# A change to a kernel

A Trainium2 kernel in raw Bass. Each change is traced through the code before it is run; then its result is given, and at the end why.

## The inputs

The reference program's inputs, by name, type and shape:

~~~text
x: float32 [8, 256, 128]
cond_1024: float32 [8, 128]
mask_Bx1x1xS_ff0: float32 [8, 1, 1, 256]
L0_cond_router_W: float32 [256, 8]
L0_cond_router_bias: float32 [8]
L0_cond_w1: float32 [128, 256]
L0_cond_w3: float32 [128, 256]
L0_cond_w2: float32 [256, 128]
L0_cond_W1e: float32 [8, 128, 128]
L0_cond_W2e: float32 [8, 128, 128]
L1_cond_W_router: float32 [8, 256]
L1_cond_router_bias: float32 [8]
L1_cond_s_w1: float32 [2, 256, 128]
L1_cond_s_w3: float32 [2, 256, 128]
L1_cond_s_w2: float32 [2, 128, 256]
L1_cond_r_w1: float32 [8, 128, 128]
L1_cond_r_w2: float32 [8, 128, 128]
L2_cond_W: float32 [128, 256]
L2_cond_b: float32 [128]
L2_cond_alpha: float32 [128]
L3_cond_c_attn_w: float32 [128, 384]
L3_cond_c_attn_b: float32 [384]
L3_cond_c_proj_w: float32 [128, 128]
L3_cond_c_proj_b: float32 [128]
L3_cond_uk_w: float32 [128, 128]
L3_cond_uk_b: float32 [128]
L3_cond_uv_w: float32 [128, 128]
L3_cond_uv_b: float32 [128]
~~~

## The kernel

This version passes the check below. Parts that the changes do not touch are left out, as marked.

~~~python
from contextlib import ExitStack
import numpy as np
import concourse.bass as bass
from concourse import mybir
F32 = mybir.dt.float32
BF16 = mybir.dt.bfloat16
F16 = mybir.dt.float16
U32 = mybir.dt.uint32
ACT = mybir.ActivationFunctionType
ALU = mybir.AluOpType
AX = mybir.AxisListType
P = 128
B, T, D = 8, 256, 128
E = 8
H, HD = 16, 8
G, J = 4, 4
HP = 32
SHARED = (2, 4)
SHARED_SCALE = (0.5 / 3.0, 0.5 / 8.0)
GATE_SCALE = (1.0 / 3.0, 1.0 / 4.0)
CHUNKS = (16, 16, 32, 32, 32, 32, 32, 32, 32)
STARTS = tuple(sum(CHUNKS[:i]) for i in range(len(CHUNKS)))
NC = len(CHUNKS)
QT = 128
NEG = -1.0e5
SC = float(1.0 / np.sqrt(HD))
EPS = 1e-9
XP = 32
ZR = 128
NHT, NHB, NHG = 3, 8, 4
NPT = 6
CAPS = {"before": (1000, 1000, 1000), "in": (900, 560, 760), "behind": (1800, 1050, 1500)}
def columns(*parts):
    at, out = 0, {}
    for *name, width in parts:
        out[name[0] if len(name) == 1 else tuple(name)] = (at, width)
        at += width
    return out, at
SMALL, N_SMALL = columns(("cond", P), ("wrx0", E), ("wrt0", E), ("wrx1", E), ("wrt1", E), ("rb0", E), ("rb1", E),
                         ("alpha", 1), ("b2", 1), ("ident", P), ("iota", E), ("selc", E))
UP, N_UP = columns(("w1", 0, 256), ("w3", 0, 256), ("e1", 0, E * P), ("w1", 1, 512), ("w3", 1, 512), ("e1", 1, E * P))
DOWN, N_DOWN = columns(("w2", 0, 256), ("e2", 0, E * P), ("w2", 1, 512), ("e2", 1, E * P))
PIECES = ((0, 0, 512), (0, 512, 1536), (1, 1536, 2560), (1, 2560, 3584))
WS = 256.0
GS = 256.0
REC, N_REC = columns(("wh", P), ("wz", P))
ATT, N_ATT = columns(("wq", G * P), ("wk", G * P), ("wv", P), ("wp", P), ("uk", G * P), ("uv", P), ("qb", G), ("kb", G),
                     ("ukb", G), ("pb", 1), ("uvb", 1), ("vb", P), ("causal", P), ("hm", J), ("hx", J), ("sq", 1), ("mq", 1),
                     ("sk", 1), ("mk", 1), ("hmk", G * H), ("hexp", P), ("maskt", B * 2))
def plan():
    units = []
    def add(key, pe, act, dve, bank, *needs):
        units.append((key, pe, act, dve, bank, needs))
    mm4 = lambda n: 4 * n / 2.4
# ... lines 55 to 57 left out
    for c in range(NC):
# ... lines 59 to 95 left out
        add(("C", c), mm4(n) + 3 * n / 2.4, 0, 0, False, (("YE", c, 1), "dve", "pe"))
        if c == 2:
            add(("IK",), 600, 0, 2500, True, (("C", 1), "pe", "pe"))
    for t in range(T // QT):
# ... lines 100 to 102 left out
        for h in range(2):
            for g in range(G):
                add(("K", t, g, h), 860, 960, 640, True, (("STEP", QT * t + 64 * h + 63), "pool", "pe"), (("IK",), "dve", "act"))
        for h in range(2):
            for g in range(G):
                add(("Q", t, g, h), 860, 960, 1400, True, (("STEP", QT * t + 64 * h + 63), "pool", "pe"), (("IK",), "dve", "act"),
                    *([(("S", t - 1, B - 1, G - 1, t - 1), "pe", "dve")] if t else []))
        prev = []
        for b in range(B):
            n_a = 4 if t == 0 else 8
            for a in range(n_a):
                add(("A", t, b, a), 430, 0, 660, True, (("K", t, G - 1, 1), "dve", "pe"), (("Q", t, G - 1, 1), "dve", "pe"))
            add(("MX", t, b), 220, 0, 320, True, (("A", t, b, n_a - 1), "dve", "dve"), (("Q", t, G - 1, 1), "dve", "pe"))
        for q in range(2):
            add(("IM", t, q), 1100, 500, 0, True, *[(("MX", t, b), "dve", "pe") for b in range(4 * q, 4 * q + 4)])
            add(("ID", t, q), 860, 0, 1300, True, (("IM", t, q), "act", "pe"))
        for b in range(B):
            for g in range(G):
                for kb in range(t + 1):
                    add(("S", t, b, g, kb), 440, 500, 0, True, (("MX", t, b), "dve", "pe"))
                    add(("AV", t, b, g, kb), 430, 0, 0, False, (("S", t, b, g, kb), "act", "pe"),
                        *([(("X", t, b - 1 - t), "dve", "pe")] if b > t else [(("X", t - 1, B - 1), "dve", "pe")] if t else []))
            add(("X", t, b), 0, 0, 2500, False, (("AV", t, b, G - 1, t), "pe", "dve"), (("ID", t, b // 4), "dve", "dve"))
        for q in range(2):
            add(("O", t, q), 860, 0, 700, True, *[(("X", t, b), "dve", "pe") for b in range(4 * q, 4 * q + 4)])
# ... lines 128 to 130 left out
    slot_of, step_slot, order = {}, {}, []
    bank_of, before, user, last_use = {}, {}, [None] * (NHT + 1), [0] * (NHT + 1)
# ... lines 133 to 136 left out
    while left or step < T:
# ... lines 138 to 146 left out
        for u in list(left):
# ... lines 148 to 174 left out
            if ok and key[0] == "E" and len(hb_users) >= NHB:
# ... lines 176 to 180 left out
            if ok and key[0] in ("S", "IM"):
# ... lines 182 to 206 left out
    parts = {"pe": [[] for _ in range(n_slots)], "act": [[] for _ in range(n_slots)], "dve": [[] for _ in range(n_slots)]}
    for at, key in order:
# ... lines 209 to 211 left out
    nth = {}
# ... lines 213 to 227 left out
    for key in parts["pool"]:
# ... lines 229 to 231 left out
def x_users(c, l):
    if c < 0:
        return []
    n = CHUNKS[c] * B
    f = 512 // n
    return ([("R", c, l, r) for r in range((n // P + 1) // 2)] + [("E", c, l, i) for i in range(E // f)] +
            [(s, c, l, i) for s in ("SA", "SB") for i in range(SHARED[l] // min(f, SHARED[l]))])
def chunk_of(t):
    return max(i for i in range(NC) if STARTS[i] <= t)
def build(nc, x_in, small_in, up_in, down_in, rec_in, att_in, maskr_in, out):
    parts, nth, steps, bank_of, before, hg_of, hb_of, n_slots = plan()
    with ExitStack() as ctx:
        def sb(name, shape, dt=F32):
            return ctx.enter_context(nc.sbuf_tensor(name, shape, dt))
        def ps(name):
            return ctx.enter_context(nc.psum_tensor(name, [P, 512], F32))
        def sem(name):
            return ctx.enter_context(nc.semaphore(name))
# ... lines 250 to 258 left out
        ident = sb("ident", [P, P], BF16)
# ... lines 260 to 277 left out
        id16 = sb("id16", [P, P], F16)
# ... lines 279 to 282 left out
        wh3 = sb("wh3", [P, 3, P], BF16)
        b3 = sb("b3", [P, 3], BF16)
        br = sb("br", [P, 2])
        leak = sb("leak", [P, 1])
        d0 = sb("d0", [P, ZR, B, 2])
        d1 = sb("d1", [P, 2, B, 2])
        hs = sb("hs", [P, T + 1, B])
        hhi = sb("hhi", [P, 2, B], F16)
        hlo = sb("hlo", [P, 2, B], F16)
# ... lines 292 to 294 left out
        fq = sb("fq", [P, G, B, QT], F16)
        qz = sb("qz", [P, G, B, J, QT], F16)
        xs = sb("xs", [P, 2, 512])
        tt = sb("tt", [P, 2, 512], F16)
# ... lines 299 to 302 left out
        vimg = sb("vimg", [P, B])
        v = sb("v", [P, B, 2, P])
        sbq = sb("sbq", [P, G])
        sbk = sb("sbk", [P, G])
# ... lines 307 to 312 left out
        eimg = sb("eimg", [P, 512])
        pt = hb[:, 0:NPT, :]
        dimg = hg[:, 2:4, :].rearrange("p a (b q) -> p (a b) q", q=QT)
        nimg = hb[:, 6:8, :].rearrange("p a (b q) -> p (a b) q", q=QT)
        on = hg[:, 0:2, :].rearrange("p a (b q) -> p (a b) q", q=QT)
        num = sb("num", [P, 2, QT])
        den = sb("den", [P, 2, QT])
        wr, wr2 = num[:, 0], den[:, 0]
# ... lines 321 to 325 left out
        hid = [ps(f"hid{i}") for i in range(NHT)] + [vbk]
# ... lines 327 to 330 left out
        in_small, in_rec, in_att = (sem(f"in_{n}") for n in ("small", "rec", "att"))
        pe_done = sem("pe_done")
        act_done = sem("act_done")
        dve_done = sem("dve_done")
        dve_link = sem("dve_link")
# ... lines 336 to 344 left out
        consts = sem("consts")
# ... lines 346 to 352 left out
        h_lo = sem("h_lo")
# ... lines 354 to 356 left out
        def S(name):
            a, n = SMALL[name]
            return small[:, a:a + n]
        def D(l, name, i):
            a, _ = DOWN[name, l]
            return down[:, a + i * P:a + i * P + P]
        def x_part(c, l, part, cols):
            return xsp1[:, part, cols] if l else xsp0[:, c % 2, part, cols]
        def A(name, i=None, w=P):
            a, n = ATT[name]
            return att[:, a:a + n] if i is None else att[:, a + i * w:a + i * w + w]
        wh = rec[:, 0:P]
        wz = rec[:, P:2 * P]
        hm, hx = A("hm"), A("hx")
# ... lines 371 to 379 left out
        kq_key, s_key, sa_key = order_of(("K", "Q"), "act"), order_of(("S",), "act"), order_of(("SA",), "act")
        kq_order = {k: i for i, k in enumerate(kq_key)}
        s_order = {k: i for i, k in enumerate(s_key)}
        def cols(c):
            return slice(STARTS[c] * B, (STARTS[c] + CHUNKS[c]) * B)
        block = ctx.enter_context(nc.Block())
        @block.sync
        def _(sp):
            sp.dma_start(small[:], small_in).then_inc(in_small, 16)
            d1_at = DOWN["w2", 1][0]
            for i in (0, 1):
                sp.dma_start(raw[:, PIECES[i][1]:PIECES[i][2]], up_in[:, PIECES[i][1]:PIECES[i][2]]).then_inc(in_up[i], 16)
            sp.dma_start(down[:, 0:d1_at], down_in[:, 0:d1_at]).then_inc(in_down[0], 16)
            sp.dma_start(x[:, cols(1)], x_in[:, cols(1)]).then_inc(in_x[1], 16)
            for i in (2, 3):
                sp.dma_start(raw[:, PIECES[i][1]:PIECES[i][2]], up_in[:, PIECES[i][1]:PIECES[i][2]]).then_inc(in_up[i], 16)
            sp.dma_start(down[:, d1_at:], down_in[:, d1_at:]).then_inc(in_down[1], 16)
            for c in range(2, NC):
                sp.dma_start(x[:, cols(c)], x_in[:, cols(c)]).then_inc(in_x[c], 16)
            sp.dma_start(att[:], att_in).then_inc(in_att, 16)
            sp.dma_start(maskr.rearrange("p b t -> p (b t)"), maskr_in).then_inc(in_att, 16)
            for t in range(T // QT):
                for q in range(2):
                    sp.wait_ge(dve_done, nth["dve", ("O", t, q)])
                    sp.dma_start(out[:, 4 * q:4 * q + 4, t * QT:(t + 1) * QT],
                                 ob[:, q, :, :]).then_inc(stored[q], 16)
            for q in range(2):
                sp.wait_ge(stored[q], 16 * (T // QT))
        @block.gpsimd
        def _(pool):
            def split_x(c):
                n = CHUNKS[c] * B
                pool.wait_ge(in_x[c], 16)
                if c >= 2:
                    pool.wait_ge(pe_done, max(nth["pe", u] for u in x_users(c - 2, 0)))
                nc.gpsimd.tensor_copy(xsp0[:, c % 2, 0, 0:n], x[:, cols(c)]).then_inc(x_hi, 1)
                pool.wait_ge(x_hi, c + 1)
                nc.gpsimd.tensor_tensor(xsp0[:, c % 2, 1, 0:n], x[:, cols(c)], xsp0[:, c % 2, 0, 0:n],
                                        ALU.subtract).then_inc(x_split, 1)
# ... lines 419 to 425 left out
            def link(ins):
                chain[0] += 1
                ins.then_inc(pool_link, 1)
                pool.wait_ge(pool_link, chain[0])
            tts, tsc = nc.gpsimd.tensor_tensor, nc.gpsimd.tensor_scalar
            for kind, *key in parts["pool"]:
# ... lines 432 to 434 left out
                elif kind == "MB":
# ... lines 436 to 439 left out
                    C = A("causal").rearrange("p (o k) -> p o k", o=1).broadcast_to([P, 2, QT])
# ... lines 441 to 474 left out
                else:
                    t, b = key
                    pool.wait_ge(dve_done, nth["dve", ("MX", t, b)])
                    if t or b >= 2:
                        t2, b2 = divmod(t * B + b - 2, B)
                        pool.wait_ge(pe_done, nth["pe", ("S", t2, b2, G - 1, t2)])
                    for g in range(G):
                        i = nc.gpsimd.tensor_tensor(
# ... lines 483 to 487 left out
        def _(act):
            act.dma_start(x[:, cols(0)], x_in[:, cols(0)]).then_inc(in_x[0], 16)
            act.dma_start(rec[:], rec_in).then_inc(in_rec, 16)
            act.dma_start(hs[:, 0, :], small_in[:, SMALL["cond"][0]:SMALL["cond"][0] + B]).then_inc(in_rec, 16)
            def unit(key):
                kind = key[0]
                if ("pe", key) in nth:
                    act.wait_ge(pe_done, nth["pe", key])
                if kind == "W":
                    _, l, i = key
                    a, b = PIECES[i][1:]
                    act.wait_ge(in_up[i], 16)
                    nc.scalar.activation(up[:, 0, a:b], raw[:, a:b], ACT.Copy, scale=WS).then_inc(act_done, 1)
                elif kind == "RT":
                    _, c, l = key
                    k = CHUNKS[c] * B // P
                    act.wait_ge(dve_done, nth["dve", ("R", c, l, 1 if k > 2 else 0)])
                    nc.scalar.activation(th[:, l, 0:k, :], lg[:, l, 0:k, :], ACT.Tanh, scale=0.5).then_inc(act_done, 1)
                elif kind == "SA":
                    _, c, l, j = key
                    n = min(512, SHARED[l] * CHUNKS[c] * B)
                    i = sa_key.index(key)
                    if i:
                        act.wait_ge(dve_done, nth["dve", sa_key[i - 1]])
                    nc.scalar.activation(sth[:, 0:n], hid[bank_of[key]][:, 0:n], ACT.Tanh,
                                         scale=0.5 / WS).then_inc(act_done, 1)
                elif kind == "E":
                    _, c, l, e = key
                    i = hb_of[key]
                    if i >= NHB:
                        act.wait_ge(dve_done, nth["dve", ("M",) + hb_key[i - NHB][1:]])
                    nc.scalar.activation(hb[:, i % NHB, :], hid[bank_of[key]][:], ACT.Gelu, scale=1 / WS).then_inc(act_done, 1)
                elif kind in ("K", "Q"):
                    _, t, g, h = key
                    i = kq_order[key]
                    if i == 0:
                        act.wait_ge(dve_done, nth["dve", ("IK",)])
                    if i >= 2:
                        act.wait_ge(dve_done, nth["dve", kq_key[i - 2]])
                    bias = A("kb" if kind == "K" else "qb", g, 1)
                    sign = A("sk" if kind == "K" else "sq")
                    nc.scalar.activation(xs[:, i % 2, :], hid[bank_of[key]][:], ACT.Identity, bias=bias)
                    nc.scalar.activation(tt[:, i % 2, :], hid[bank_of[key]][:], ACT.Identity, bias=(sbk if kind == "K" else sbq)[:, g:g + 1],
                                         scale=sign).then_inc(act_done, 1)
                elif kind == "IM":
                    _, t, q = key
                    act.wait_ge(dve_done, nth["dve", ("YE", NC - 1, 1)])
                    if (t, q) != (0, 0):
                        prev = ("ID", t, 0) if q else ("ID", t - 1, 1)
                        act.wait_ge(pe_done, nth["pe", prev])
                    else:
                        act.wait_ge(pool_set, 3)
                    nc.scalar.activation(eimg[0:H, :], hid[bank_of[key]][0:H, :], ACT.Exp, scale=SC).then_inc(act_done, 1)
                elif kind == "S":
                    _, t, b, g, kb = key
                    i = s_order[key]
                    if i >= NPT:
                        act.wait_ge(pe_done, nth["pe", ("AV",) + s_key[i - NPT][1:]])
                    nc.scalar.activation(pt[:, i % NPT, :], hid[bank_of[key]][:], ACT.Exp,
                                         bias=A("maskt", b * 2 + kb, 1), scale=SC).then_inc(act_done, 1)
            act.wait_ge(consts, 1)
            for s in range(n_slots):
                t = steps.get(s)
                if t is not None:
# ... lines 552 to 554 left out
                    nc.scalar.activation(d1[:, t % 2, :, 0], cbk[c % 2][:, o:o + B], ACT.Tanh,
                                         scale=0.5).then_inc(gate_th, 1)
                for key in parts["act"][s]:
                    unit(key)
                if t is not None:
                    act.wait_ge(blend, t + 1)
                    new = vps.rearrange("p (b o) -> p b o", o=2)[:, :, 1]
                    if t + 1 < T:
                        nc.scalar.activation(hhi[:, (t + 1) % 2, :], new, ACT.Tanh).then_inc(h_hi, 1)
                    nc.scalar.activation(hs[:, t + 1, :], new, ACT.Tanh).then_inc(h_full, 1)
        @block.tensor
        def _(pe):
            def free(key):
                k = before[key]
                if bank_of[key] == NHT:
                    pe.wait_ge(h_full, T)
                if k:
                    eng = "act" if k[0] in ("E", "IM", "S") else "dve"
                    pe.wait_ge(act_done if eng == "act" else dve_done, nth[eng, k])
            def unit(key):
                kind = key[0]
# ... lines 576 to 618 left out
                elif kind == "Y":
# ... lines 620 to 625 left out
                    if first and c:
                        pe.wait_ge(dve_done, nth["dve", ("YE", c - 1, l)])
                    if c == 0 and first:
                        pe.wait_ge(in_down[l], 16)
# ... lines 630 to 634 left out
                elif kind == "C":
                    _, c = key
                    n = CHUNKS[c] * B
                    pe.wait_ge(dve_done, nth["dve", ("YE", c, 1)])
                    if c >= 2:
                        pe.wait_ge(gate_th, STARTS[c - 1])
                    cb = cbk[c % 2][:, 0:n]
                    pe.matmul(cb, wz, x[:, cols(c)], start=True, stop=True)
                    for i in range(3):
                        m = pe.matmul(cb, ident[:], b3[:, i:i + 1].broadcast_to([P, n]), start=False, stop=True,
# ... lines 645 to 656 left out
                elif kind == "A":
                    _, t, b, a = key
                    pe.wait_ge(dve_done, nth["dve", ("K", t, G - 1, 1)])
                    pe.wait_ge(dve_done, nth["dve", ("Q", t, G - 1, 1)])
# ... lines 661 to 679 left out
                elif kind == "IM":
                    _, t, q = key
                    for i in range(4):
                        b = 4 * q + i
                        pe.wait_ge(dve_done, nth["dve", ("MX", t, b)])
                        pe.matmul(hk[0:H, i * QT:i * QT + QT], mneg[:, b, :], ident[:], start=i == 0, stop=True,
                                  skip_group_check=True)
# ... lines 687 to 689 left out
                elif kind == "ID":
                    _, t, q = key
                    pe.wait_ge(act_done, nth["act", ("IM", t, q)])
                    m = pe.matmul(hk[:], A("hexp"), eimg[:], start=True, stop=True)
                elif kind == "S":
                    _, t, b, g, kb = key
                    pe.wait_ge(dve_done, nth["dve", ("MX", t, b)])
                    pe.matmul(hk[:], kp[:, g, b, kb * QT:kb * QT + QT], qz[:, g, b, :, :].rearrange("p j q -> p (j q)"),
                              start=True, stop=True)
# ... lines 699 to 705 left out
                elif kind == "AV":
                    _, t, b, g, kb = key
                    pe.wait_ge(act_done, nth["act", ("S", t, b, g, kb)])
                    pe.wait_ge(dve_done, nth["dve", ("V", t, 1)])
                    if g == 0 and kb == 0 and (t or b):
                        pe.wait_ge(dve_done, nth["dve", ("X", t, b - 1 - t) if b > t else ("X", t - 1, B - 1)])
# ... lines 712 to 718 left out
                elif kind == "O":
                    _, t, q = key
                    pe.wait_ge(dve_done, nth["dve", ("X", t, 4 * q + 3)])
                    m = pe.matmul(hk[:], A("wp"), on[:, 4 * q:4 * q + 4, :], start=True, stop=True)
                m.then_inc(pe_done, 1)
            def x_ready(kind, c, l):
                if l:
                    pe.wait_ge(dve_done, nth["dve", ("YE", c, 0)])
                else:
                    pe.wait_ge(x_split, c + 1)
                if c == 0 and kind[0] in "SE":
                    pe.wait_ge(dve_done, nth["dve", ("W", l, 2 * l + (kind == "E"))])
            def times_x(into, c, l, name, i):
                a, n = UP[name, l][0] + i * P, CHUNKS[c] * B
                for j, (pw, px) in enumerate(((0, 0), (0, 1), (1, 0))):
                    m = pe.matmul(into, up[:, pw, a:a + P], x_part(c, l, px, slice(0, n)), start=j == 0, stop=j == 2)
                return m
# ... lines 736 to 739 left out
            pe.wait_ge(in_rec, 32)
            pe.wait_ge(consts, 1)
            pe.wait_ge(pool_set, 4)
            for s in range(n_slots):
                t = steps.get(s)
                if t is not None:
# ... lines 746 to 752 left out
                    pe.wait_ge(h_lo, t + 1)
# ... lines 754 to 759 left out
        def _(dve):
            chain = [0]
            def link(ins):
                chain[0] += 1
                ins.then_inc(dve_link, 1)
                dve.wait_ge(dve_link, chain[0])
            tts = nc.vector.tensor_tensor
# ... lines 767 to 769 left out
            nc.vector.tensor_copy(ident[:], S("ident"))
            nc.vector.tensor_copy(id16[:], S("ident"))
# ... lines 772 to 778 left out
            dve.wait_ge(in_rec, 32)
            link(nc.vector.tensor_copy(wh3[:, 0, :], wh))
            link(tts(wr[:], wh, wh3[:, 0, :], ALU.subtract))
            link(nc.vector.tensor_copy(wh3[:, 1, :], wr[:]))
            link(tts(wr2[:], wr[:], wh3[:, 1, :], ALU.subtract))
            nc.vector.tensor_copy(wh3[:, 2, :], wr2[:])
            link(nc.vector.tensor_copy(b3[:, 0:1], S("b2")))
            link(tts(br[:, 0:1], S("b2"), b3[:, 0:1], ALU.subtract))
            link(nc.vector.tensor_copy(b3[:, 1:2], br[:, 0:1]))
            link(tts(br[:, 1:2], br[:, 0:1], b3[:, 1:2], ALU.subtract))
            nc.vector.tensor_copy(b3[:, 2:3], br[:, 1:2])
            link(nc.vector.tensor_copy(hhi[:, 0, :], hs[:, 0, :]))
            tts(hlo[:, 0, :], hs[:, 0, :], hhi[:, 0, :], ALU.subtract).then_inc(h_lo, 1)
            dve.wait_ge(cond_pe, 1)
            tc_copy = nc.vector.tensor_copy(tc[:].rearrange("p l e -> p (l e)"), hid[0][:, 0:2 * E])
            tc_copy.then_inc(consts, 1)
            dve.wait_ge(consts, 1)
            def unit(key, half):
                kind = key[0]
                last = half != 0
                if ("pe", key) in nth:
                    dve.wait_ge(pe_done, nth["pe", key])
                if key in bank_of:
                    hk = hid[bank_of[key]]
# ... lines 803 to 809 left out
                if kind == "W":
                    _, l, i = key
                    a, b = PIECES[i][1:]
                    dve.wait_ge(act_done, nth["act", key])
                    i = stt(up[:, 1, a:b], raw[:, a:b], WS, up[:, 0, a:b], ALU.mult, ALU.subtract)
                elif kind == "IK":
# ... lines 816 to 900 left out
                elif kind in ("K", "Q"):
# ... lines 902 to 904 left out
                    if kind == "K":
                        dve.wait_ge(masks, 4)
                    dve.wait_ge(act_done, nth["act", key])
                    xv = xs[:, i2, :].rearrange("p (b t) -> p b t", b=B)
                    tv = tt[:, i2, :].rearrange("p (b t) -> p b t", b=B)
                    if kind == "K":
                        i = stt(kp[:, g, :, t0:t0 + 64], xv, A("mk"), tv, ALU.mult, ALU.add)
                    else:
                        if t:
                            dve.wait_ge(pe_done, nth["pe", ("S", t - 1, B - 1, G - 1, t - 1)])
                        q0 = 64 * h
                        link(stt(fq[:, g, :, q0:q0 + 64], xv, A("mq"), tv, ALU.mult, ALU.add))
                        for j in range(J):
                            i = tsc(qz[:, g, :, j, q0:q0 + 64], fq[:, g, :, q0:q0 + 64], hm[:, j:j + 1], None, ALU.mult)
# ... lines 919 to 927 left out
                elif kind == "MX":
                    _, t, b = key
                    dve.wait_ge(dve_done, nth["dve", ("A", t, b, (4 if t == 0 else 8) - 1)])
                    if t:
                        dve.wait_ge(pe_done, nth["pe", ("S", t - 1, b, G - 1, t - 1)])
                        dve.wait_ge(lm_ready, (t - 1) * B + b + 1)
                    link(tts(mm[:, b, :], hk[:, 0:H], wm[:, b, :], ALU.max))
                    i = tsc(mneg[:, b, :], mm[:, b, :], -1.0, None, ALU.mult)
                elif kind == "ID":
                    _, t, q = key
                    d = hk[:].rearrange("p (b q) -> p b q", b=4)
                    if t:
                        dve.wait_ge(dve_done, nth["dve", ("X", t - 1, B - 1)])
                    nc.vector.tensor_copy(dimg[:, 4 * q:4 * q + 4, :], d)
                    i = tts(nimg[:, 4 * q:4 * q + 4, :], d,
                            vimg[:, 4 * q:4 * q + 4].rearrange("p (b o) -> p b o", o=1).broadcast_to([P, 4, QT]), ALU.mult)
                elif kind == "X":
                    _, t, b = key
                    dve.wait_ge(pe_done, nth["pe", ("AV", t, b, G - 1, t)])
                    dve.wait_ge(dve_done, nth["dve", ("ID", t, b // 4)])
                    if t and b % 4 == 0:
                        dve.wait_ge(pe_done, nth["pe", ("O", t - 1, b // 4)])
                    nbk, dbk = cbk if t and b % 2 else ybk
                    for j in range(J):
                        w = slice(j * QT, j * QT + QT)
                        nsrc = nimg[:, b, :] if j == 0 else num[:, (j - 1) % 2, :]
                        dsrc = dimg[:, b, :] if j == 0 else den[:, (j - 1) % 2, :]
                        stt(num[:, j % 2, :], nbk[:, w], hx[:, j:j + 1], nsrc, ALU.mult, ALU.add)
                        link(stt(den[:, j % 2, :], dbk[:, w], hx[:, j:j + 1], dsrc, ALU.mult, ALU.add))
                    link(nc.vector.reciprocal(den[:, 0, :], den[:, 1, :]))
                    i = tts(on[:, b, :], num[:, 1, :], den[:, 0, :], ALU.mult)
# ... lines 959 to 968 left out
            def hg_free(key):
                i = hg_of[key]
                if i >= NHG:
                    k = hg_key[i - NHG]
                    y = ("Y", k[1], k[2], "e" if k[0] == "M" else "s", k[3])
                    dve.wait_ge(pe_done, nth["pe", y])
# ... lines 975 to 1003 left out
HALVED = ("GT", "SA", "SB", "M", "YE", "O")
def padded(a):
    lead = a.shape[:-2]
    out = np.zeros(lead + (G, J, HP), a.dtype)
    for r in range(3):
        out[..., r * HD:(r + 1) * HD] = a.reshape(lead + (G, J, HD))
    return out.reshape(lead + (G * J * HP,))
def constants():
# ... lines 1012 to 1017 left out
    return {
        "ident": np.eye(P, dtype=np.float32), "iota": np.tile(np.arange(E, dtype=np.float32), (P, 1)),
# ... lines 1020 to 1025 left out
def kernel(**inputs):
# ... lines 1027 to 1033 left out
    def pack(layout, total, blocks):
        out = np.zeros((P, total), np.float32)
        for name, (at, width) in layout.items():
            out[:, at:at + width] = (blocks if name in blocks else con)[name]
        return out
    L0, L1, L2, L3 = (lambda n, l=l: a[f"L{l}_cond_{n}"] for l in range(4))
    small = pack(SMALL, N_SMALL, {
        "cond": np.tile(a["cond_1024"].T, (1, P // B)), "wrx0": L0("router_W")[:D], "wrt0": L0("router_W")[D:],
# ... lines 1042 to 1063 left out
    args = [nc.dram_tensor(n, v.shape, mybir.dt.from_np(v.dtype), kind="ExternalInput").ap() for n, v in arrays.items()]
    out = nc.dram_tensor("out_dram", (P, B, T), F32, kind="ExternalOutput").ap()
# ... lines 1066 to 1069 left out
~~~

## The check

Each version is built for the chip and then run in the instruction-level simulator with its race detector on. The run must end, and the outputs must be finite and agree with the reference within bounds. A version can fail by a data race, a semaphore race, a deadlock, NaN or inf, wrong values, a read of memory that it has not written, or a refusal by the build. The simulator fills memory that was never written with NaN and refuses most reads of bytes that still belong to an earlier tile.

## Change 1, to the kernel above

~~~diff
--- before.py
+++ after.py
@@ -28,8 +28,9 @@
 XP = 32
 ZR = 128
 NHT, NHB, NHG = 3, 8, 4
+AHEAD = (2, 2)
 NPT = 6
-CAPS = {"before": (1000, 1000, 1000), "in": (900, 560, 760), "behind": (1800, 1050, 1500)}
+CAPS = {"before": (1000, 1000, 1000), "in": (1100, 900, 1100), "behind": (1800, 1050, 1500)}
 def columns(*parts):
     at, out = 0, {}
     for *name, width in parts:
@@ -93,7 +94,7 @@
             last = [("Y", c, l, "e", i) for i in range(E // f)] + [("Y", c, l, "s", i) for i in range(SHARED[l] // fs)]
             add(("YE", c, l), 0, 0, (100 + n * 1.05) * (1 if l else 2.6), False, *[(y, "pe", "dve") for y in last],
                 *([(u, "pe", "dve") for u in x_users(c - 1, 1)] if l == 0 else []))
-        add(("C", c), mm4(n) + 3 * n / 2.4, 0, 0, False, (("YE", c, 1), "dve", "pe"))
+        add(("C", c), mm4(n) + 2 * n / 2.4, 0, 0, False, (("YE", c, 1), "dve", "pe"))
         if c == 2:
             add(("IK",), 600, 0, 2500, True, (("C", 1), "pe", "pe"))
     for t in range(T // QT):
@@ -102,29 +103,41 @@
             add(("V", t, v), 880, 0, 640, True, kq)
         for h in range(2):
             for g in range(G):
-                add(("K", t, g, h), 860, 960, 640, True, (("STEP", QT * t + 64 * h + 63), "pool", "pe"), (("IK",), "dve", "act"))
+                add(("K", t, g, h), 860, 1240, 660, True, (("STEP", QT * t + 64 * h + 63), "pool", "pe"), (("IK",), "dve", "act"))
         for h in range(2):
             for g in range(G):
-                add(("Q", t, g, h), 860, 960, 1400, True, (("STEP", QT * t + 64 * h + 63), "pool", "pe"), (("IK",), "dve", "act"),
+                add(("Q", t, g, h), 860, 1240, 660, True, (("STEP", QT * t + 64 * h + 63), "pool", "pe"), (("IK",), "dve", "act"),
                     *([(("S", t - 1, B - 1, G - 1, t - 1), "pe", "dve")] if t else []))
-        prev = []
-        for b in range(B):
-            n_a = 4 if t == 0 else 8
+                for i in range(2):
+                    add(("QZ", t, g, h, i), 0, 0, 530, False, (("Q", t, g, h), "dve", "dve"))
+        n_a = 4 if t == 0 else 8
+        def maxima(b):
             for a in range(n_a):
-                add(("A", t, b, a), 430, 0, 660, True, (("K", t, G - 1, 1), "dve", "pe"), (("Q", t, G - 1, 1), "dve", "pe"))
+                add(("A", t, b, a), 430, 0, 660, True, (("K", t, G - 1, 1), "dve", "pe"), (("QZ", t, G - 1, 1, 1), "dve", "pe"))
             add(("MX", t, b), 220, 0, 320, True, (("A", t, b, n_a - 1), "dve", "dve"), (("Q", t, G - 1, 1), "dve", "pe"))
-        for q in range(2):
-            add(("IM", t, q), 1100, 500, 0, True, *[(("MX", t, b), "dve", "pe") for b in range(4 * q, 4 * q + 4)])
-            add(("ID", t, q), 860, 0, 1300, True, (("IM", t, q), "act", "pe"))
+        def image(q):
+            add(("IM", t, q), 550, 300, 0, True, *[(("MX", t, b), "dve", "pe") for b in (2 * q, 2 * q + 1)])
+            add(("ID", t, q), 430, 0, 650, True, (("IM", t, q), "act", "pe"))
+        for b in range(AHEAD[t]):
+            maxima(b)
+            if b % 2:
+                image(b // 2)
         for b in range(B):
             for g in range(G):
                 for kb in range(t + 1):
                     add(("S", t, b, g, kb), 440, 500, 0, True, (("MX", t, b), "dve", "pe"))
                     add(("AV", t, b, g, kb), 430, 0, 0, False, (("S", t, b, g, kb), "act", "pe"),
-                        *([(("X", t, b - 1 - t), "dve", "pe")] if b > t else [(("X", t - 1, B - 1), "dve", "pe")] if t else []))
-            add(("X", t, b), 0, 0, 2500, False, (("AV", t, b, G - 1, t), "pe", "dve"), (("ID", t, b // 4), "dve", "dve"))
-        for q in range(2):
-            add(("O", t, q), 860, 0, 700, True, *[(("X", t, b), "dve", "pe") for b in range(4 * q, 4 * q + 4)])
+                        *([(("X", t, b - 1 - t, 1), "dve", "pe")] if b > t else [(("X", t - 1, B - 1, 1), "dve", "pe")] if t else []))
+            if b + AHEAD[t] < B:
+                maxima(b + AHEAD[t])
+                if (b + AHEAD[t]) % 2:
+                    image((b + AHEAD[t]) // 2)
+            add(("X", t, b, 0), 0, 0, 1050, False, (("AV", t, b, G - 1, t), "pe", "dve"), (("ID", t, b // 2), "dve", "dve"))
+            add(("X", t, b, 1), 0, 0, 1050, False, (("X", t, b, 0), "dve", "dve"))
+            add(("X", t, b, 2), 0, 0, 1100, False, (("X", t, b, 1), "dve", "dve"))
+            if b % 4 == 3:
+                q = b // 4
+                add(("O", t, q), 860, 0, 700, True, *[(("X", t, b, 2), "dve", "pe") for b in range(4 * q, 4 * q + 4)])
     info = {u[0]: u for u in units}
     later = {k: {"pe": 0, "act": 1, "dve": 2 if u[2] else 1, "pool": 1} for k, u in info.items()}
     apart = lambda of, by: 0 if of == by else 3 if of == "pool" else 1
@@ -178,6 +191,11 @@
                 ok = k in slot_of and slot_of[k] + later[k]["dve"] <= s
             if ok and key[0] == "SA":
                 ok = not any(k[0] == "SA" and ("SB",) + k[1:] not in slot_of for k in slot_of)
+            if ok and key[0] == "S" and key[4] == key[1]:
+                _, t, b, g, _ = key
+                ok = slot_of["MX", t, b] + 5 <= s
+                if ok and b >= 2:
+                    ok = slot_of["S", t, b - 2, G - 1, t] + 4 <= s
             if ok and key[0] in ("S", "IM"):
                 ok = ("YE", NC - 1, 1) in slot_of and slot_of["YE", NC - 1, 1] + 1 < s
             if ok and key[0] == "AV" and key[1] and key[2] % 2:
@@ -281,8 +299,7 @@
         silu = sb("silu", [P, 2, 512])
         sth, sgl = silu[:, 0], silu[:, 1]
         wh3 = sb("wh3", [P, 3, P], BF16)
-        b3 = sb("b3", [P, 3], BF16)
-        br = sb("br", [P, 2])
+        b2 = sb("b2", [P, 2], F16)
         leak = sb("leak", [P, 1])
         d0 = sb("d0", [P, ZR, B, 2])
         d1 = sb("d1", [P, 2, B, 2])
@@ -310,7 +327,7 @@
         mm = sb("mm", [P, B, H])
         mneg = sb("mneg", [P, B, H], BF16)
         lm = sb("lm", [P, 2, H, QT], BF16)
-        eimg = sb("eimg", [P, 512])
+        eimg = sb("eimg", [P, 2 * QT])
         pt = hb[:, 0:NPT, :]
         dimg = hg[:, 2:4, :].rearrange("p a (b q) -> p (a b) q", q=QT)
         nimg = hb[:, 6:8, :].rearrange("p a (b q) -> p (a b) q", q=QT)
@@ -489,9 +506,9 @@
             act.dma_start(x[:, cols(0)], x_in[:, cols(0)]).then_inc(in_x[0], 16)
             act.dma_start(rec[:], rec_in).then_inc(in_rec, 16)
             act.dma_start(hs[:, 0, :], small_in[:, SMALL["cond"][0]:SMALL["cond"][0] + B]).then_inc(in_rec, 16)
-            def unit(key):
+            def unit(key, half=None):
                 kind = key[0]
-                if ("pe", key) in nth:
+                if ("pe", key) in nth and half != 1:
                     act.wait_ge(pe_done, nth["pe", key])
                 if kind == "W":
                     _, l, i = key
@@ -520,24 +537,26 @@
                 elif kind in ("K", "Q"):
                     _, t, g, h = key
                     i = kq_order[key]
-                    if i == 0:
-                        act.wait_ge(dve_done, nth["dve", ("IK",)])
-                    if i >= 2:
-                        act.wait_ge(dve_done, nth["dve", kq_key[i - 2]])
-                    bias = A("kb" if kind == "K" else "qb", g, 1)
-                    sign = A("sk" if kind == "K" else "sq")
-                    nc.scalar.activation(xs[:, i % 2, :], hid[bank_of[key]][:], ACT.Identity, bias=bias)
-                    nc.scalar.activation(tt[:, i % 2, :], hid[bank_of[key]][:], ACT.Identity, bias=(sbk if kind == "K" else sbq)[:, g:g + 1],
-                                         scale=sign).then_inc(act_done, 1)
+                    if half != 1:
+                        if i == 0:
+                            act.wait_ge(dve_done, nth["dve", ("IK",)])
+                        if i >= 2:
+                            act.wait_ge(dve_done, nth["dve", kq_key[i - 2]])
+                        nc.scalar.activation(xs[:, i % 2, :], hid[bank_of[key]][:], ACT.Identity,
+                                             bias=A("kb" if kind == "K" else "qb", g, 1))
+                    if half != 0:
+                        nc.scalar.activation(tt[:, i % 2, :], hid[bank_of[key]][:], ACT.Identity,
+                                             bias=(sbk if kind == "K" else sbq)[:, g:g + 1],
+                                             scale=A("sk" if kind == "K" else "sq")).then_inc(act_done, 1)
                 elif kind == "IM":
                     _, t, q = key
                     act.wait_ge(dve_done, nth["dve", ("YE", NC - 1, 1)])
                     if (t, q) != (0, 0):
-                        prev = ("ID", t, 0) if q else ("ID", t - 1, 1)
+                        prev = ("ID", t, q - 1) if q else ("ID", t - 1, B // 2 - 1)
                         act.wait_ge(pe_done, nth["pe", prev])
                     else:
                         act.wait_ge(pool_set, 3)
-                    nc.scalar.activation(eimg[0:H, :], hid[bank_of[key]][0:H, :], ACT.Exp, scale=SC).then_inc(act_done, 1)
+                    nc.scalar.activation(eimg[0:H, :], hid[bank_of[key]][0:H, 0:2 * QT], ACT.Exp, scale=SC).then_inc(act_done, 1)
                 elif kind == "S":
                     _, t, b, g, kb = key
                     i = s_order[key]
@@ -554,14 +573,18 @@
                     o = (t - STARTS[c]) * B
                     nc.scalar.activation(d1[:, t % 2, :, 0], cbk[c % 2][:, o:o + B], ACT.Tanh,
                                          scale=0.5).then_inc(gate_th, 1)
-                for key in parts["act"][s]:
-                    unit(key)
+                units = parts["act"][s]
+                cut = t is not None and len(units) == 1 and units[0][0] in ("K", "Q")
+                for key in units:
+                    unit(key, 0 if cut else None)
                 if t is not None:
                     act.wait_ge(blend, t + 1)
                     new = vps.rearrange("p (b o) -> p b o", o=2)[:, :, 1]
                     if t + 1 < T:
                         nc.scalar.activation(hhi[:, (t + 1) % 2, :], new, ACT.Tanh).then_inc(h_hi, 1)
                     nc.scalar.activation(hs[:, t + 1, :], new, ACT.Tanh).then_inc(h_full, 1)
+                if cut:
+                    unit(units[0], 1)
         @block.tensor
         def _(pe):
             def free(key):
@@ -640,8 +663,8 @@
                         pe.wait_ge(gate_th, STARTS[c - 1])
                     cb = cbk[c % 2][:, 0:n]
                     pe.matmul(cb, wz, x[:, cols(c)], start=True, stop=True)
-                    for i in range(3):
-                        m = pe.matmul(cb, ident[:], b3[:, i:i + 1].broadcast_to([P, n]), start=False, stop=True,
+                    for i in range(2):
+                        m = pe.matmul(cb, id16[:], b2[:, i:i + 1].broadcast_to([P, n]), start=False, stop=True,
                                       skip_group_check=True)
                 elif kind in ("K", "Q"):
                     _, t, g, h = key
@@ -657,7 +680,7 @@
                 elif kind == "A":
                     _, t, b, a = key
                     pe.wait_ge(dve_done, nth["dve", ("K", t, G - 1, 1)])
-                    pe.wait_ge(dve_done, nth["dve", ("Q", t, G - 1, 1)])
+                    pe.wait_ge(dve_done, nth["dve", ("QZ", t, G - 1, 1, 1)])
                     if (t, b, a) == (0, 0, 0):
                         pe.wait_ge(masks, 4)
                     if t == 0:
@@ -679,8 +702,8 @@
                         m = pe.matmul(hk[:, 0:H], fq[:, g, b, :], kbd[:, g, b, :], start=g == 0, stop=g == G - 1)
                 elif kind == "IM":
                     _, t, q = key
-                    for i in range(4):
-                        b = 4 * q + i
+                    for i in range(2):
+                        b = 2 * q + i
                         pe.wait_ge(dve_done, nth["dve", ("MX", t, b)])
                         pe.matmul(hk[0:H, i * QT:i * QT + QT], mneg[:, b, :], ident[:], start=i == 0, stop=True,
                                   skip_group_check=True)
@@ -690,7 +713,7 @@
                 elif kind == "ID":
                     _, t, q = key
                     pe.wait_ge(act_done, nth["act", ("IM", t, q)])
-                    m = pe.matmul(hk[:], A("hexp"), eimg[:], start=True, stop=True)
+                    m = pe.matmul(hk[:, 0:2 * QT], A("hexp"), eimg[:], start=True, stop=True)
                 elif kind == "S":
                     _, t, b, g, kb = key
                     pe.wait_ge(dve_done, nth["dve", ("MX", t, b)])
@@ -708,7 +731,7 @@
                     pe.wait_ge(act_done, nth["act", ("S", t, b, g, kb)])
                     pe.wait_ge(dve_done, nth["dve", ("V", t, 1)])
                     if g == 0 and kb == 0 and (t or b):
-                        pe.wait_ge(dve_done, nth["dve", ("X", t, b - 1 - t) if b > t else ("X", t - 1, B - 1)])
+                        pe.wait_ge(dve_done, nth["dve", ("X", t, b - 1 - t, 1) if b > t else ("X", t - 1, B - 1, 1)])
                         if t:
                             pe.wait_ge(h_full, T)
                     nbk, dbk = cbk if t and b % 2 else ybk
@@ -718,7 +741,7 @@
                     m = pe.matmul(dbk[r, :], ones[:], p, start=kb == 0, stop=kb == t)
                 elif kind == "O":
                     _, t, q = key
-                    pe.wait_ge(dve_done, nth["dve", ("X", t, 4 * q + 3)])
+                    pe.wait_ge(dve_done, nth["dve", ("X", t, 4 * q + 3, 2)])
                     m = pe.matmul(hk[:], A("wp"), on[:, 4 * q:4 * q + 4, :], start=True, stop=True)
                 m.then_inc(pe_done, 1)
             def x_ready(kind, c, l):
@@ -782,11 +805,8 @@
             link(nc.vector.tensor_copy(wh3[:, 1, :], wr[:]))
             link(tts(wr2[:], wr[:], wh3[:, 1, :], ALU.subtract))
             nc.vector.tensor_copy(wh3[:, 2, :], wr2[:])
-            link(nc.vector.tensor_copy(b3[:, 0:1], S("b2")))
-            link(tts(br[:, 0:1], S("b2"), b3[:, 0:1], ALU.subtract))
-            link(nc.vector.tensor_copy(b3[:, 1:2], br[:, 0:1]))
-            link(tts(br[:, 1:2], br[:, 0:1], b3[:, 1:2], ALU.subtract))
-            nc.vector.tensor_copy(b3[:, 2:3], br[:, 1:2])
+            link(nc.vector.tensor_copy(b2[:, 0:1], S("b2")))
+            tts(b2[:, 1:2], S("b2"), b2[:, 0:1], ALU.subtract)
             link(nc.vector.tensor_copy(hhi[:, 0, :], hs[:, 0, :]))
             tts(hlo[:, 0, :], hs[:, 0, :], hhi[:, 0, :], ALU.subtract).then_inc(h_lo, 1)
             dve.wait_ge(cond_pe, 1)
@@ -913,9 +933,13 @@
                         if t:
                             dve.wait_ge(pe_done, nth["pe", ("S", t - 1, B - 1, G - 1, t - 1)])
                         q0 = 64 * h
-                        link(stt(fq[:, g, :, q0:q0 + 64], xv, A("mq"), tv, ALU.mult, ALU.add))
-                        for j in range(J):
-                            i = tsc(qz[:, g, :, j, q0:q0 + 64], fq[:, g, :, q0:q0 + 64], hm[:, j:j + 1], None, ALU.mult)
+                        i = stt(fq[:, g, :, q0:q0 + 64], xv, A("mq"), tv, ALU.mult, ALU.add)
+                elif kind == "QZ":
+                    _, t, g, h, i2 = key
+                    q0 = 64 * h
+                    dve.wait_ge(dve_done, nth["dve", ("Q", t, g, h)])
+                    for j in (2 * i2, 2 * i2 + 1):
+                        i = tsc(qz[:, g, :, j, q0:q0 + 64], fq[:, g, :, q0:q0 + 64], hm[:, j:j + 1], None, ALU.mult)
                 elif kind == "V":
                     _, t, q = key
                     i = tts(v[:, 4 * q:4 * q + 4, t, :], hk[:].rearrange("p (b d) -> p b d", b=4),
@@ -935,27 +959,34 @@
                     i = tsc(mneg[:, b, :], mm[:, b, :], -1.0, None, ALU.mult)
                 elif kind == "ID":
                     _, t, q = key
-                    d = hk[:].rearrange("p (b q) -> p b q", b=4)
+                    d = hk[:, 0:2 * QT].rearrange("p (b q) -> p b q", b=2)
+                    r = slice(2 * q, 2 * q + 2)
                     if t:
-                        dve.wait_ge(dve_done, nth["dve", ("X", t - 1, B - 1)])
-                    nc.vector.tensor_copy(dimg[:, 4 * q:4 * q + 4, :], d)
-                    i = tts(nimg[:, 4 * q:4 * q + 4, :], d,
-                            vimg[:, 4 * q:4 * q + 4].rearrange("p (b o) -> p b o", o=1).broadcast_to([P, 4, QT]), ALU.mult)
+                        dve.wait_ge(dve_done, nth["dve", ("X", t - 1, B - 1, 1)])
+                    nc.vector.tensor_copy(dimg[:, r, :], d)
+                    i = tts(nimg[:, r, :], d,
+                            vimg[:, r].rearrange("p (b o) -> p b o", o=1).broadcast_to([P, 2, QT]), ALU.mult)
                 elif kind == "X":
-                    _, t, b = key
+                    _, t, b, part = key
                     dve.wait_ge(pe_done, nth["pe", ("AV", t, b, G - 1, t)])
-                    dve.wait_ge(dve_done, nth["dve", ("ID", t, b // 4)])
-                    if t and b % 4 == 0:
-                        dve.wait_ge(pe_done, nth["pe", ("O", t - 1, b // 4)])
+                    dve.wait_ge(dve_done, nth["dve", ("ID", t, b // 2)])
                     nbk, dbk = cbk if t and b % 2 else ybk
-                    for j in range(J):
-                        w = slice(j * QT, j * QT + QT)
-                        nsrc = nimg[:, b, :] if j == 0 else num[:, (j - 1) % 2, :]
-                        dsrc = dimg[:, b, :] if j == 0 else den[:, (j - 1) % 2, :]
-                        stt(num[:, j % 2, :], nbk[:, w], hx[:, j:j + 1], nsrc, ALU.mult, ALU.add)
-                        link(stt(den[:, j % 2, :], dbk[:, w], hx[:, j:j + 1], dsrc, ALU.mult, ALU.add))
-                    link(nc.vector.reciprocal(den[:, 0, :], den[:, 1, :]))
-                    i = tts(on[:, b, :], num[:, 1, :], den[:, 0, :], ALU.mult)
+                    if part < 2:
+                        for j in (2 * part, 2 * part + 1):
+                            w = slice(j * QT, j * QT + QT)
+                            for bank, sums, image in ((dbk, den, dimg), (nbk, num, nimg)):
+                                if j % 2:
+                                    dve.wait_ge(dve_link, chain[0] - 1)
+                                i = stt(sums[:, j % 2, :], bank[:, w], hx[:, j:j + 1],
+                                        sums[:, (j - 1) % 2, :] if j else image[:, b, :], ALU.mult, ALU.add)
+                                if j % 2 == 0:
+                                    chain[0] += 1
+                                    i.then_inc(dve_link, 1)
+                    else:
+                        if t and b % 4 == 0:
+                            dve.wait_ge(pe_done, nth["pe", ("O", t - 1, b // 4)])
+                        link(nc.vector.reciprocal(den[:, 0, :], den[:, 1, :]))
+                        i = tts(on[:, b, :], num[:, 1, :], den[:, 0, :], ALU.mult)
                 elif kind == "O":
                     _, t, q = key
                     h0, h1 = (0, 4) if half is None else (2 * half, 2 * half + 2)
~~~

### Trace

1. Hunks in order.
- Constants: `AHEAD = (2, 2)`, new `CAPS["in"]`; schedule only.
- `C` cost; `K`/`Q` costs; new DVE unit `QZ`; `IM`/`ID` per pair of b (q = 0..3); `X` split in parts 0, 1, 2; `maxima` and `image` interleaved with `S`/`AV`.
- Placement rule for diagonal `S`; schedule only.
- `b3`, `br` replaced by `b2` [P, 2] F16; `eimg` shrinks to [P, 256].
- ACT: `unit(key, half)`; K/Q cut around the `hhi`/`hs` Tanh; `IM` predecessor and width.
- PE: `C` uses `id16`, `b2`; `A` waits on QZ; `IM` two b; `ID` writes `hk[:, 0:256]`; `AV` waits on X part 1; `O` on X part 2.
- DVE: `b2` setup; `QZ` writes `qz`; `ID` on 2 b; `X` rewritten with new `dve_link` counting on `num`, `den`.
The bodies of `plan`, the helper `stt` and the DVE main loop are left out and are not guessed at.

2. `b2`. `link(tensor_copy(b2[:, 0:1], S("b2")))` increments and waits, so the subtract reads a finished column. The subtract into `b2[:, 1:2]` has no increment of its own; the next instruction is `link(tensor_copy(hhi...))`, and later `tc_copy.then_inc(consts, 1)`; PE has `pe.wait_ge(consts, 1)` before its loop, and `C` also waits on `YE`. Both matmul operands are F16, `id16` written at setup. Two fp16 parts hold about 22 bits. No fault. The removed links carried only their own read-after-write pairs.

3. ACT cut. Half 0 waits `pe_done`, `IK` (i == 0) and `kq_key[i - 2]`, then writes `xs[:, i % 2]`. Half 1 writes `tt[:, i % 2]` later on the same sequencer, so those waits were passed before it. Is the `act_done` count disturbed? Only half 1 increments, once per unit, and the Tanh instructions between use `h_hi`, `h_full`. `cut` needs `len(units) == 1`, so the order of `act_done` increments is unchanged. The bank is released through `free`, which waits on the DVE part of a K/Q unit, and that part waits `act_done`. Closed by `dve.wait_ge(act_done, nth["act", key])`.

4. QZ. It reads `fq` after `dve.wait_ge(dve_done, nth["dve", ("Q", t, g, h)])`, replacing the link. Its overwrite of `qz` for t = 1 follows Q's `wait_ge(pe_done, S(t-1, B-1, G-1, t-1))` on the same queue. j runs 0,1 for i2 = 0 and 2,3 for i2 = 1, covering J = 4. `S` reads `qz` after `MX`, which follows `A`, which waits `("QZ", t, G-1, 1, 1)`. That this is the last QZ rests on the plan order; with list order it is. Sound as printed.

5. IM/ID shapes. `IM` q = 0 writes columns 0:128, 128:256 for b = 0, 1; q = 3 for b = 6, 7. ACT reads `[0:H, 0:256]` into `eimg[0:H, :]`, 256 wide. `prev` for (0,1) is ID(0,0), for (1,0) ID(0,3). `ID` matmul: moving 256 columns, output 256. DVE writes `dimg[:, 2q:2q+2]`, and X(b) waits ID(b // 2). The lines after the `IM` matmul (687 to 689) and the pool initialisation of `eimg` rows past H are left out. The printed indices agree.

6. Bank reuse by `AV`. It overwrites `nbk`/`dbk` after X part 1 of the earlier user: for t = 0, b - 1; for t = 1, b - 2 (same parity bank) or X(0,7,1). Parts 0 and 1 read the banks for j = 0..3; part 2 reads only `num`, `den`. The last instruction of part 1 is the `nbk` read for j = 3, which carries `dve_done`. `ID` at t = 1 waits X(0,7,1), after every read of `dimg`/`nimg` (j = 0). Both close.

7. X part 0, run with `chain[0] = c`.
- j = 0, den: writes `den[:, 0]` from `dimg`, chain c+1, increments.
- j = 0, num: writes `num[:, 0]`, chain c+2, increments.
- j = 1, den: `wait_ge(dve_link, chain[0] - 1)` = c+1, den0 done; reads den0, writes den1. No increment.
- j = 1, num: the chain has not moved since j is odd, so the wait is again c+1. It reads `num[:, 0]`, whose writer raises `dve_link` to c+2.
Is the write of num0 ordered before this read? The only printed wait is for c+1, met by the den instruction. No wait for c+2 precedes the read. The passing version had `link` on the den instruction, issued after the num one, before each next j. The Trainium skill, "VectorE: DVE Perf Modes", states that the pipeline drain is no visibility fence for a same-engine read-after-write and that the compiler treats such a pair as needing a semaphore; it also reports that one intervening DVE op removed the measured staleness, and here den j = 1 intervenes. So the values may come out right, but no semaphore orders the two accesses, and the check has the race detector on. The kernel itself guards even non-adjacent same-engine reads with `dve_done` self-waits (`MX`, `X`, `QZ`). This pair occurs on every schedule, first at X(0,0,0).

8. X part 1, chain c' on entry. Its printed waits are on AV and ID only, both already met in part 0. j = 2, den reads `den[:, 1]`, written by j = 1 den in part 0, which had no increment; j = 2, num reads `num[:, 1]`, written by the last instruction of part 0, which carries `dve_done`. No printed line waits on `nth["dve", ("X", t, b, 0)]`. A later `link` from an unrelated unit could cover it on some schedule, but nothing guarantees it. j = 3 num repeats step 7's gap: wait c'+1, writer of num0 at c'+2.

9. X part 2. `reciprocal(den[:, 0], den[:, 1])` reads den1 from j = 3, with no printed wait on X part 1; only the num j = 3 instruction stands between. The removed `link` after j = 3 was this guard. `on[:, b]` reads num1 after the reciprocal's link, and the moved `O(t-1)` wait still precedes the write of `on`. The reciprocal read is a further unordered pair.

10. Counts and build. `dve_link` increments and `chain[0]` move together (two per part), so no wait asks for a value never reached. j odd instructions take only the final `dve_done`, so no instruction gets two increments. Each `stt` has at most one PSUM tensor input. SBUF use shrinks. Deadlock from the interleaved plan cannot be traced in the printed lines; `maxima(b + 2)` is added after its needs.

11. Weighing. Certain on every schedule: the read of `num[:, 0]` at j = 1 behind a wait for c+1 while its writer signals c+2 (step 7). Behind it come the unguarded cross-part reads of `den[:, 1]` and `num[:, 1]` (steps 8, 9). The other hunks close on printed lines. The build should succeed, and the run is expected to stop on a data race on `num` in SBUF at X(0,0,0).

Verdict before the run: it fails with a data race (chance of passing: 12 in 100).

### Result

The version failed with a data race.

~~~text
RaceCondition: Single-core race (core 0)
READ(num) without proper synchronization with prior op WRITE(num) which is DVE instruction #1389, but this READ is only synchronized with DVE instructions through #1388.
Prior Instruction I-11888 : DVE TensorScalarPtr out=[dt.float32@num_set:[[256, 128], [1, 128]]] in=[dt.float32@ybk0_set:[[512, 128], [1, 128]], dt.float32@att_set+2194:[[2410, 128], [1, 1]], dt.float32@hb_set+3072:[[4096, 128], [1, 128]]] op0=AluOpType.mult reverse0=False op1=AluOpType.add reverse1=False apply_transpose=False is_tensor_scalar_addr=False is_scalar_tensor_tensor=True is_tensor_tensor_scan=False negate_second_output=False  update:S[dve_link]++1
Current Instruction I-11892 : DVE TensorScalarPtr wait:S[dve_link]>=157 out=[dt.float32@num_set+128:[[256, 128], [1, 128]]] in=[dt.float32@ybk0_set+128:[[512, 128], [1, 128]], dt.float32@att_set+2195:[[2410, 128], [1, 1]], dt.float32@num_set:[[256, 128], [1, 128]]] op0=AluOpType.mult reverse0=False op1=AluOpType.add reverse1=False apply_transpose=False is_tensor_scalar_addr=False is_scalar_tensor_tensor=True is_tensor_tensor_scan=False negate_second_output=False  update:S[dve_done]++1
~~~

## Trying a fix

Step 7 found it: I-11892 is the j = 1 `num` update, its wait for 157 is c+1, and its operand's writer, I-11888 (#1389), raises `dve_link` to 158. Steps 8 and 9 name the same slip between parts, mended here by `dve_done` waits.

~~~diff
--- before.py
+++ after.py
@@ -971,4 +971,6 @@
                     dve.wait_ge(pe_done, nth["pe", ("AV", t, b, G - 1, t)])
                     dve.wait_ge(dve_done, nth["dve", ("ID", t, b // 2)])
+                    if part:
+                        dve.wait_ge(dve_done, nth["dve", ("X", t, b, part - 1)])
                     nbk, dbk = cbk if t and b % 2 else ybk
                     if part < 2:
@@ -977,5 +979,5 @@
                             for bank, sums, image in ((dbk, den, dimg), (nbk, num, nimg)):
                                 if j % 2:
-                                    dve.wait_ge(dve_link, chain[0] - 1)
+                                    dve.wait_ge(dve_link, chain[0])
                                 i = stt(sums[:, j % 2, :], bank[:, w], hx[:, j:j + 1],
                                         sums[:, (j - 1) % 2, :] if j else image[:, b, :], ALU.mult, ALU.add)
~~~

Both odd updates now wait for c+2, so `den[:, 0]` and `num[:, 0]` are finished. Parts 1 and 2 wait for the preceding part's last instruction, which covers `den[:, 1]` and `num[:, 1]`. No increment is added, and every awaited count comes from earlier DVE work, so a new deadlock is unlikely. The remaining risk is a hidden fault: an interleaving of X units of different b, or left-out lines on `eimg`. Chance of passing: 77 in 100.

The patched version passed the check.

The run confirms the two edits together; neither was tried alone, and the patched version was not run on a chip. They cure the reported fault but add more order than needed: each odd `den` update now also waits for the `num` update before it, whose result it does not read. The `dve_done` waits answer steps 8 and 9, which rest on left-out lines, so their need is a guess.

## Why change 1 failed

The message fits the rule: on VectorE, a same-engine read of what was written needs a wait that proves the write complete, such as one met by its writer or by a later compute instruction of that engine, or an explicit drain. Before the change, `link` sat on the `den` sum, issued after the `num` sum, and so covered both. In the measurement that step 7 cites, one intervening DVE op removed the staleness, and here one `den` sum stands between writer and reader. A chip may therefore give right values, but the measurement is no guarantee, and the failing version was not run on a chip.

The trace in hindsight. Step 7 decided it, and its counts c+1 and c+2 hold. Steps 8 and 9 rested on left-out lines: the head of the DVE `unit` and the DVE main loop may already order one part behind another. "Nothing guarantees it", "only the num j = 3 instruction stands between" and "a further unordered pair" were therefore not established, nor were step 11's "unguarded cross-part reads". The failing run stopped before it could test them, and the patched version adds waits there, so its pass does not show that they were needed. Of steps 8 and 9, the j = 3 `num` gap alone follows from printed lines, and the edit to `chain[0]` closes it. Step 10's "two per part" holds for parts 0 and 1 only: part 2 raises `dve_link` once, through the `link` on the reciprocal. Step 11's "The other hunks close on printed lines" claims too much, since steps 4, 5 and 10 themselves lean on the plan order and on left-out lines. The build succeeded, as steps 10 and 11 expected, and the patched version ran to its end without a deadlock.

To carry over. When two interleaved accumulation chains on VectorE share one counting semaphore, check for each reader that its wait value reaches the increment of that reader's own writer or of a later compute instruction of the engine. Here the odd updates do not raise `dve_link`, so the one offset `chain[0] - 1` fits only the chain issued first.
